# A change to a kernel

A Trainium2 kernel in raw Bass. Each change is traced through the code before it is run; then its result is given, and at the end why.

## The inputs

From the reference program:

~~~python
kernel_name = 'mk_adaln_ffn_d1_seqx_r4_1ecc4f'
~~~

The reference program's inputs, by name, type and shape:

~~~text
x: float32 [8, 256, 1024]
itok_B_2_6: int32 [8]
L0_cond_W_gate: float32 [2752, 1024]
L0_cond_W_up: float32 [2752, 1024]
L0_cond_W_down: float32 [1024, 2752]
L0_cond_A_gate: float32 [1, 16, 16, 1024]
L0_cond_B_gate: float32 [1, 16, 2752, 16]
L0_cond_A_up: float32 [1, 16, 16, 1024]
L0_cond_B_up: float32 [1, 16, 2752, 16]
L0_cond_A_down: float32 [1, 16, 16, 2752]
L0_cond_B_down: float32 [1, 16, 1024, 16]
L0_ffn_W_gate: float32 [1024, 8]
L0_ffn_b_gate: float32 [8]
L0_ffn_W_e: float32 [8, 1024, 1024]
L0_ffn_b_e: float32 [8, 1024]
~~~

## The kernel

This version passes the check below. Parts that the changes do not touch are left out, as marked.

~~~python
from contextlib import ExitStack
import concourse.bass as bass
from concourse import mybir
F32 = mybir.dt.float32
F32R = mybir.dt.float32r
BF16 = mybir.dt.bfloat16
I32 = mybir.dt.int32
U32 = mybir.dt.uint32
ALU = mybir.AluOpType
ACT = mybir.ActivationFunctionType
AX = mybir.AxisListType
T = 2048
H = 1024
F = 2752
NG = 4
NC = 22
# ... lines 17 to 24 stand in the diff
         (0, 6): S2 + 17, (0, 7): S2 + 18, (1, 0): S2 + 19, (1, 1): S2 + 20, (1, 2): S2 + 21}
class Jobs:
    def __init__(self):
        self.jobs = []
    def add(self, key, fn, *args):
        self.jobs.append((key, len(self.jobs), fn, args))
    def run(self, eng):
        for _, _, fn, args in sorted(self.jobs, key=lambda j: j[:2]):
# ... lines 33 to 37 left out
def unit_down(g, h, j):
    return g * NU + S2 + 11 * h + j
# ... lines 40 to 54 left out
def build(nc, xp, xn, wp, agu, bgu, bdn, itok, wgt, wgb, bg, we, be, cst_f, cst_i, ident_d, ut_d, out):
    pieces = piece_list()
    at = {p: i for i, p in enumerate(pieces)}
    LT = [(12 + t, h, t % 2) for h in range(2) for t in range(4)]
    LT_AT = {(q, h): m for m, (q, h, _) in enumerate(LT)}
    NP = len(pieces)
    ctx = ExitStack()
    with ctx:
        def sb(name, shape, dt):
            return ctx.enter_context(nc.sbuf_tensor(name, shape, dt))
        def sem(name):
            return ctx.enter_context(nc.semaphore(name))
# ... lines 67 to 70 left out
        RN = LO + 2 * LA
        R = sb("R", [128, RN], F32R)
        ring = sb("ring", [128, RW * 2048], F32R)
        TT = sb("TT", [96, 3, 512], F32R)
        raw = sb("raw", [128, RW, 1024], F32)
        AB = sb("AB", [128, 2240], F32)
        braw = AB[0:96, 0:1024].rearrange("p (a n) -> p a n", a=2)
        araw = AB[:, 1024:2240].rearrange("p (a n) -> p a n", a=2)
        ybuf = sb("ybuf", [128, 4, 1024], F32)
        sbuf2 = sb("sbuf2", [128, 4, 512], F32)
        ytp = sb("ytp", [128, 1024], F32)
        ident = sb("ident", [128, 128], F32)
        ut = sb("ut", [128, 256], BF16)
        cf = sb("cf", [128, 352], F32)
        ci = sb("ci", [128, 32], F32)
        wg_s = sb("wg_s", [128, 8, 8], F32)
        bg_s = sb("bg_s", [128, 8], F32)
        Lp = sb("Lp", [128, 2, 4, 8], F32)
        Lg = sb("Lg", [128, 16, 8], F32)
        mx = sb("mx", [128, 16, 8], F32)
        mi = sb("mi", [128, 16, 8], U32)
        lorai = sb("lorai", [128, 8], I32)
        loraf = sb("loraf", [128, 8], F32)
# ... lines 94 to 102 stand in the diff
        PS = ctx.enter_context(nc.psum_tensor("PS", [128, 8, 512], F32))
        def x_t(part, k):
            return R[:, XO + part * 4096 + k * 512: XO + part * 4096 + (k + 1) * 512]
        def act_t(c, part):
            o = AO + c * 1024 + part * 512
            return R[:, o:o + 512]
        def b_t(slot):
            return R[0:96, BO + slot * 512: BO + (slot + 1) * 512]
        def a_t(b):
            return R[:, LO + b * LA: LO + (b + 1) * LA]
        def ring_t(n, part):
            o = (n % RW) * 2048 + part * 1024
            return ring[:, o:o + 1024]
# ... lines 116 to 118 left out
        s_w0, s_w0h, s_w0l = sem("s_w0"), sem("s_w0h"), sem("s_w0l")
        s_c = sem("s_c")
        s_cb = sem("s_cb")
        s_init = sem("s_init")
        s_idx = sem("s_idx")
        s_raw = [sem(f"s_raw{i}") for i in range(RW)]
        s_hi, s_lo = sem("s_hi"), sem("s_lo")
        s_pe = sem("s_pe")
        s_silu, s_a, s_ah = sem("s_silu"), sem("s_a"), sem("s_ah")
        s_act, s_u21 = sem("s_act"), sem("s_u21")
        s_braw = [sem("s_braw0"), sem("s_braw1")]
        s_bh, s_bl = sem("s_bh"), sem("s_bl")
        s_ar, s_lh, s_ll = sem("s_ar"), sem("s_lh"), sem("s_ll")
# ... lines 132 to 138 stand in the diff
        s_x0 = sem("s_x0")
# ... lines 140 to 145 stand in the diff
        s_bias, s_zc, s_ba = sem("s_bias"), sem("s_zc"), sem("s_ba")
        s_gd = [sem(f"s_gd{i}") for i in range(3)]
        s_tp, s_tc, s_tlo = sem("s_tp"), sem("s_tc"), sem("s_tlo")
        s_blk, s_zr, s_sc = sem("s_blk"), sem("s_zr"), sem("s_sc")
# ... lines 150 to 159 stand in the diff
        block = ctx.enter_context(nc.Block())
        def logit_unit(o):
            return 2 * (o // 3)
        @block.sync
        def _(sp):
            def load(i):
                kind, a, b = pieces[i]
                if i >= RW:
                    sp.wait_ge(s_lo, i - RW + 1)
                if kind == "x":
                    src = xp[a * 4 + b]
                elif kind == "w":
                    src = wp[b]
                else:
                    src = we[a, b]
                sp.dma_start(raw[:, i % RW, :], src).then_inc(s_raw[i % RW], 16)
# ... lines 176 to 179 left out
                return "w", g + 1, logit_unit(4 * (s - 2) + 3) + 7
            def load_wb(n):
                if n >= 2:
                    sp.wait_ge(s_lm, 4 * (n - 1))
                sp.dma_start(ytp[:, (n % 2) * 512:(n % 2) * 512 + 512],
# ... lines 185 to 195 stand in the diff
                             be[ex].partition_broadcast(128)).then_inc(s_bias, 16)
            sp.dma_start(raw[:, 0, 0:512], wp[0][:, 0:512]).then_inc(s_w0, 16)
            load(1)
            sp.dma_start(raw[:, 0, 512:1024], wp[0][:, 512:1024]).then_inc(s_raw[0], 16)
            sp.dma_start(lorai[:, :], itok.partition_broadcast(128)).then_inc(s_c, 16)
            sp.dma_start(ci[:, :], cst_i).then_inc(s_c, 16)
            load(2)
            for dst, src in ((ident[:, :], ident_d), (ut[:, :], ut_d), (cf[:, :], cst_f), (wg_s[:, :, :], wgt),
                             (bg_s[:, :], bg.partition_broadcast(128))):
                sp.dma_start(dst, src).then_inc(s_cb, 16)
# ... lines 206 to 217 left out
        def ioa(ap):
            return bass.IndirectOffsetOnAxis(ap=ap, axis=0)
        def gather_a(e, g):
            if g == 0:
                e.wait_ge(s_idx, 3)
            else:
                e.wait_ge(s_ll, 2 * g)
            for b in range(2):
                e.indirect_dma_start(out=araw[:, b, :], out_offset=None, in_=agu,
                                     in_offset=ioa(idx_a[:, 2 * g + b:2 * g + b + 1])).then_inc(s_ar, 16)
        def gather_b(e, g, i):
# ... lines 229 to 231 left out
            if i < NC:
                for b in range(2):
                    e.indirect_dma_start(out=braw[:, n % 2, b * 256:(b + 1) * 256], out_offset=None, in_=bgu,
                                         in_offset=ioa(idx_b[0:96, 2 * g + b, i:i + 1])).then_inc(s_braw[n % 2], 16)
            else:
                h, b = divmod(i - NC, 2)
                e.indirect_dma_start(out=braw[:, n % 2, :], out_offset=None, in_=bdn,
                                     in_offset=ioa(idx_d[0:96, 2 * g + b, h:h + 1])).then_inc(s_braw[n % 2], 16)
        def braw_value(n):
            return 16 * sum(2 if m % 26 < NC else 1 for m in range(n % 2, n + 1, 2))
        def b_use(g, i):
            if i < NC:
                return unit_up(g, i)
            return unit_down(g, (i - NC) // 2, 10)
        def store_y(e, g, h, t0, t1):
            e.wait_ge(s_ya, 4 * g + 2 * h + (t1 + 1) // 2)
# ... lines 248 to 254 stand in the diff
                e.dma_start(out[T:T + 128, :], xn[0:128, :]).then_inc(s_x0, 16)
        for g in range(NG):
            pool.add(g * NU - 30, gather_a, g)
            for i in range(26):
                n = g * 26 + i
                p2 = n - 2
                pool.add(b_use(p2 // 26, p2 % 26) - 6 if n >= 2 else -20, gather_b, g, i)
            pool.add(g * NU + 10, lambda e, g=g: (e.wait_ge(s_pe, g * NU + 6), copy_x(e, g)))
            pool.add(g * NU + NU - 11, store_y, g, 0, 0, 4)
            if g < NG - 1:
                pool.add(g * NU + NU - 0.5, store_y, g, 1, 0, 4)
# ... lines 266 to 302 stand in the diff
        act = Jobs()
        dve = Jobs()
        def arrived(e, i):
            e.wait_ge(s_raw[i % RW], 16 * (i // RW + 1))
        def piece_dst(i, part):
# ... lines 308 to 317 left out
        def split_hi(e, i):
            kind, a, b = pieces[i]
            if i == 0:
                e.wait_ge(s_w0, 16)
                e.activation(ring_t(0, 0)[:, 0:512], raw[:, 0, 0:512], ACT.Copy).then_inc(s_w0h, 1)
                return
            if i == 1:
                arrived(e, 1)
                e.activation(piece_dst(1, 0), raw[:, 1, :], ACT.Copy).then_inc(s_w0h, 1)
                arrived(e, 0)
                e.activation(ring_t(0, 0)[:, 512:1024], raw[:, 0, 512:1024], ACT.Copy).then_inc(s_hi, 2)
# ... lines 329 to 338 left out
            e.activation(piece_dst(i, 0), raw[:, i % RW, :], ACT.Copy).then_inc(s_hi, 1)
        def split_lo(e, i):
            if i == 0:
                e.wait_ge(s_w0h, 1)
                e.tensor_tensor(ring_t(0, 1)[:, 0:512], raw[:, 0, 0:512], ring_t(0, 0)[:, 0:512],
                                ALU.subtract).then_inc(s_w0l, 1)
                return
            if i == 1:
                e.wait_ge(s_w0h, 2)
                e.tensor_tensor(piece_dst(1, 1), raw[:, 1, :], piece_dst(1, 0), ALU.subtract).then_inc(s_w0l, 1)
                e.wait_ge(s_hi, 2)
                e.tensor_tensor(ring_t(0, 1)[:, 512:1024], raw[:, 0, 512:1024], ring_t(0, 0)[:, 512:1024],
                                ALU.subtract).then_inc(s_lo, 2)
                return
            e.wait_ge(s_hi, i + 1)
            e.tensor_tensor(piece_dst(i, 1), raw[:, i % RW, :], piece_dst(i, 0), ALU.subtract).then_inc(s_lo, 1)
# ... lines 355 to 367 left out
        def a_hi(e, g):
            e.wait_ge(s_ar, 32 * (g + 1))
            e.wait_ge(s_init, 1)
            e.wait_ge(s_ba, 1)
            if g:
                e.wait_ge(s_pe, unit_down(g - 1, 0, 1) + 1)
            for b in range(2):
                e.activation(grp(a_t(b), 0), araw[:, b, :].rearrange("p (q m) -> p q m", m=16),
                             ACT.Copy).then_inc(s_lh, 1)
        def a_lo(e, g):
            for b in range(2):
                e.wait_ge(s_lh, 2 * g + b + 1)
                e.tensor_tensor(grp(a_t(b), 16), araw[:, b, :].rearrange("p (q m) -> p q m", m=16),
                                grp(a_t(b), 0), ALU.subtract).then_inc(s_ll, 1)
        def b_hi(e, n):
# ... lines 383 to 385 left out
            e.activation(b_t(n % 2), braw[:, n % 2, :], ACT.Copy).then_inc(s_bh, 1)
        def b_lo(e, n):
            e.wait_ge(s_bh, n + 1)
            m = b_t(n % 2)[32:64, :]
            e.tensor_tensor(m, braw[32:64, n % 2, :], m, ALU.subtract).then_inc(s_bl, 1)
# ... lines 391 to 396 left out
        def t_lo(e, g):
            e.wait_ge(s_th, 6 * g + 4)
            for q in range(2):
                e.scalar_tensor_tensor(out=TT[64:96, q, :], in0=PS[32 * q:32 * q + 32, 2, :], scalar=0.5,
                                       in1=TT[0:32, q, :], op0=ALU.mult, op1=ALU.subtract).then_inc(s_tl, 1)
        def td_hi(e, g):
            e.wait_ge(s_t, 2 * g + 2)
            for r in range(2):
                e.activation(TT[32 * r:32 * r + 32, 2, :], PS[0:32, 4, :], ACT.Copy, scale=0.5).then_inc(s_th, 1)
        def td_lo(e, g):
            e.wait_ge(s_th, 6 * g + 6)
            e.scalar_tensor_tensor(out=TT[64:96, 2, :], in0=PS[0:32, 4, :], scalar=0.5, in1=TT[0:32, 2, :],
                                   op0=ALU.mult, op1=ALU.subtract).then_inc(s_tl, 1)
        def silu(e, g, c):
# ... lines 411 to 414 left out
            bank = 2 * (c % 2)
            if c < NC - 1:
                e.activation(sbuf2[:, c % 2, :], PS[:, bank, :], ACT.Silu).then_inc(s_silu, 1)
            else:
                e.wait_ge(s_act, n)
                e.activation(sbuf2[0:64, c % 2, :], PS[0:64, bank, :], ACT.Silu).then_inc(s_silu, 1)
                e.activation(sbuf2[0:64, 2, :], PS[64:128, bank, :], ACT.Copy).then_inc(s_u21, 1)
        def gated(e, g, c):
            n = g * NC + c
            e.wait_ge(s_silu, n + 1)
            if n >= 2:
                e.wait_ge(s_act, n - 1)
            if c < NC - 1:
                e.wait_ge(s_pe, unit_up(g, c) + 1)
                e.tensor_tensor(sbuf2[:, 2 + c % 2, :], sbuf2[:, c % 2, :], PS[:, 2 * (c % 2) + 1, :],
                                ALU.mult).then_inc(s_a, 1)
            else:
                e.wait_ge(s_u21, g + 1)
                e.tensor_tensor(sbuf2[0:64, 2 + c % 2, :], sbuf2[0:64, c % 2, :], sbuf2[0:64, 2, :],
                                ALU.mult).then_inc(s_a, 1)
        def act_hi(e, g, c):
# ... lines 436 to 438 left out
            e.activation(act_t(c, 0)[0:p, :], sbuf2[0:p, 2 + c % 2, :], ACT.Copy).then_inc(s_ah, 1)
        def act_lo(e, g, c):
# ... lines 441 to 446 left out
            e.tensor_tensor(dst, sbuf2[0:p, 2 + c % 2, :], act_t(c, 0)[0:p, :], ALU.subtract).then_inc(s_act, 1)
        def y_out(e, g, h, tt, s):
            if tt < 3:
                e.wait_ge(s_z, g * 6 + h * 3 + tt + 1)
            else:
                e.wait_ge(s_pe, unit_down(g, h, 10) + 1)
            if g and h == 0:
                e.wait_ge(s_yst, 32 * g)
                e.wait_ge(s_lm, 64 * g)
            dst = ybuf[:, tt, h * 512:(h + 1) * 512]
            if s is s_ya:
                e.activation(dst, PS[:, 4 * h + tt, :], ACT.Copy).then_inc(s, 1)
            else:
                e.tensor_copy(dst, PS[:, 4 * h + tt, :]).then_inc(s, 1)
        def lt_copy(e, m):
            q, h, slot = LT[m]
            e.wait_ge(s_lt, m + 1)
            if m >= 2:
                e.wait_ge(s_lg, m - 1)
            e.activation(ytp[:, slot * 512:(slot + 1) * 512], PS[:, slot, :], ACT.Copy).then_inc(s_lc, 1)
# ... lines 467 to 475 left out
        def choice(e, g):
            e.wait_ge(s_L, 4 * (g + 1) if g < NG - 1 else 18)
            ts = slice(4 * g, 4 * g + 4)
            ids = mi[:, ts, 0:2].rearrange("p t (s o) -> p s t o", o=1)
            e.tensor_tensor(oh[:, :, ts, :], io8.rearrange("p (a b e) -> p a b e", a=1, b=1).to_broadcast([128, 2, 4, 8]),
                            ids.to_broadcast([128, 2, 4, 8]), ALU.is_equal).then_inc(s_oe, 1)
            e.wait_ge(s_oe, g + 1)
            e.tensor_tensor(msk[:, ts, :], oh[:, 0, ts, :], oh[:, 1, ts, :], ALU.add).then_inc(s_m, 1)
        def l_step(e, g, o):
# ... lines 485 to 494 left out
            e.tensor_tensor_reduce(out=PS[:, 5 + n % 3, :], in0=ybuf[:, tt, h * 512:(h + 1) * 512],
                                   in1=ytp[:, (s % 2) * 512:(s % 2) * 512 + 512], scale=1.0, scalar=0.0,
                                   op0=ALU.mult, op1=ALU.add, accum_out=Lp[:, h, tt, x:x + 1]).then_inc(s_lm, 1)
# ... lines 498 to 542 left out
        for q in range(12, 16):
            act.add(unit_down(NG - 1, 1, q - 11) + 0.06, lt_copy, LT_AT[q, 0])
            act.add(unit_down(NG - 1, 1, 10) + 0.2, lt_copy, LT_AT[q, 1])
            if q % 2:
                dve.add(unit_down(NG - 1, 1, 10) + 0.3, l_add, q - 1)
# ... lines 548 to 558 stand in the diff
                e.wait_ge(s_blk, b)
            tp = PS[:, 2 * (b % 2):2 * (b % 2) + 2, :].rearrange("p a n -> p (a n)")
            e.wait_ge(s_tlo, b)
            e.activation(ytp[:, :], tp, ACT.Copy)
            e.activation(ring_t(b % 2, 0), tp, ACT.Copy).then_inc(s_tc, 1)
        def blk_out(e, b):
            e.wait_ge(s_blk, b + 2)
            if b >= 2:
                e.wait_ge(s_sc, 16 * (b - 1))
            z = PS[:, 4 + 2 * (b % 2):6 + 2 * (b % 2), :]
            y = sbuf2[:, 2 * (b % 2):2 * (b % 2) + 2, :]
            e.activation(y, z, ACT.Copy).then_inc(s_zc, 1)
            e.wait_ge(s_ba, b + 2)
# ... lines 572 to 578 stand in the diff
            elif b < NB:
                with e.If(used > b):
                    fn(*args)
        @block.gpsimd
        def _(e):
            e.memset(R[:, LO:LO + LA].bitcast(F32), 0.0).then_inc(s_init, 1)
# ... lines 585 to 609 stand in the diff
                n[0] += 1
                ins.then_inc(s_v, 1)
                e.wait_ge(s_v, n[0])
            return link
        def adapter_rows(e):
            link = linker(e, 0)
            e.wait_ge(s_c, 32)
            link(e.tensor_copy(loraf[:, :], lorai[:, :]))
            link(e.scalar_tensor_tensor(out=idx_a[:, :], in0=loraf[:, :], scalar=128.0,
                                        in1=ci[:, 24:25].to_broadcast([128, 8]), op0=ALU.mult, op1=ALU.add))
            l3 = loraf[:, :].rearrange("p (b o) -> p b o", o=1)
            link(e.scalar_tensor_tensor(out=idx_b[:, :, :], in0=l3.to_broadcast([128, 8, NC]), scalar=352.0,
                                        in1=cB.rearrange("p (o c) -> p o c", o=1).to_broadcast([128, 8, NC]),
                                        op0=ALU.mult, op1=ALU.add))
            e.scalar_tensor_tensor(out=idx_d[:, :, :], in0=l3.to_broadcast([128, 8, 2]), scalar=32.0,
# ... lines 625 to 643 stand in the diff
                                 tri.rearrange("p (e j) -> p e j", j=8), ALU.mult))
            link(e.tensor_reduce(RT[:, 392:408], cmp2, AX.X, ALU.add))
# ... lines 646 to 651 stand in the diff
            with nc.allow_low_precision(reason="whole numbers under 2^13"):
                link(e.tensor_reduce(posi[:, 0, :].rearrange("p (s t) -> p s t", s=2), at_row, AX.X, ALU.add))
# ... lines 654 to 694 stand in the diff
                    i = at[("e", ex, k)]
                    arrived(e, i)
                    link(e.tensor_copy(s_w_t(ex, k, 0), raw[:, i % RW, :]))
                    e.tensor_tensor(s_w_t(ex, k, 1), raw[:, i % RW, :], s_w_t(ex, k, 0), ALU.subtract).then_inc(s_lo, 1)
        @block.tensor
        def _(e):
            def mm3(out_, hi, lo, whi, wlo, start, stop=False):
# ... lines 702 to 704 left out
            def lora_in(g):
                e.wait_ge(s_ll, 2 * g + 2)
# ... lines 707 to 722 left out
            def first(g, c, q):
                n = g * NU + 2 * c + q
                bank = 2 * (c % 2) + q
                m0 = g * NC + c
                e.wait_ge(*((s_w0l, 1) if n == 0 else (s_lo, at[("w", g, 2 * c + q)] + 1)))
# ... lines 728 to 738 left out
                for k in range(8):
# ... lines 740 to 742 left out
                    elif c == 0 and q == 0 and k % 2 == 0:
                        e.wait_ge(s_lo, at[("x", g, k // 2)] + 1)
# ... lines 745 to 747 left out
                if c == NC - 1:
                    lora_out(g, c, bank, 0, False)
                    lora_out(g, c, bank, 1, True).then_inc(s_pe, 1)
# ... lines 751 to 756 left out
                else:
                    lora_out(g, c, bank, q, True).then_inc(s_pe, 1)
            def lora_down_in(g, c):
                e.wait_ge(s_act, g * NC + c + 1)
                if c == 0 and g:
                    e.wait_ge(s_ya, 4 * g)
                for part in range(2 if c < NC - 1 else 1):
                    for b in range(2):
                        m = e.matmul(PS[:, 4, b * 256:(b + 1) * 256], a_t(b)[:, (16 + c) * 32:(16 + c) * 32 + 128],
                                     act_t(c, part)[:, b * 256:(b + 1) * 256],
                                     start=(c == 0 and part == 0 and b == 0), stop=(c == NC - 1),
                                     skip_group_check=True)
                if c == NC - 1:
                    m.then_inc(s_t, 1)
            def down(g, h, j):
                n = unit_down(g, h, j)
                e.wait_ge(s_lo, at[("w", g, n - g * NU)] + 1)
                e.wait_ge(s_act, g * NC + 2 * j + 2 if h == 0 else g * NC + NC)
                if j == 0 and h == 0:
                    e.wait_ge(s_a, g * NC + NC - 1)
                if j == 0 and h == 1:
# ... lines 778 to 783 stand in the diff
                    o = PS[:, 4 * h + tt, :]
                    ts = slice(tt * 128, (tt + 1) * 128)
                    whi, wlo = (x[:, cc * 512:(cc + 1) * 512] for x in w)
                    if c < NC - 1:
                        return mm3(o, act_t(c, 0)[:, ts], act_t(c, 1)[:, ts], whi, wlo, start=(c == 0))
# ... lines 789 to 799 left out
                e.wait_ge(s_bl, g * 26 + NC + 2 * h + 2)
# ... lines 801 to 811 left out
            def logit_turn(m):
# ... lines 813 to 822 left out
                i.then_inc(s_lt, 1)
            def logit_sum(m):
# ... lines 825 to 827 left out
                for k in range(4):
                    i = e.matmul(PS[:, 2 + (q - 12) // 2, col:col + 8],
                                 ytp[:, slot * 512 + k * 128:slot * 512 + (k + 1) * 128], wg_s[:, 4 * h + k, :],
                                 start=(k == 0 and h == 0 and q % 2 == 0), stop=(k == 3 and h == 1),
                                 skip_group_check=True)
                i.then_inc(s_lg, 1)
            for g in range(NG):
                for c in range(NC):
                    first(g, c, 0)
                    if c < NC - 1:
                        first(g, c, 1)
                    if c:
                        lora_down_in(g, c - 1)
                for h in range(2):
                    for j in range(11):
# ... lines 843 to 848 stand in the diff
                            if 2 <= j <= 5:
                                logit_sum(LT_AT[10 + j, 0])
            last = [LT_AT[12 + t, 1] for t in range(4)]
            logit_turn(last[2])
            logit_sum(last[1])
# ... lines 854 to 900 stand in the diff
                    e.wait_ge(s_tc, b + 1)
                    e.wait_ge(s_tlo, b + 1)
                e.wait_ge(s_lo, ready)
                if b >= 2:
                    e.wait_ge(s_zc, b - 1)
                def products(ks):
                    for k in ks:
                        kk = slice(k * 128, (k + 1) * 128)
# ... lines 909 to 915 stand in the diff
                if b < 31:
                    turn(b + 1)
# ... lines 918 to 924 stand in the diff
def tables():
    import numpy as np
    p = np.arange(128)
# ... lines 928 to 934 stand in the diff
    cf[:, 144:208] = (e[None, :] < e[:, None]).reshape(-1)
    cf[:, 208:336] = np.arange(128)
    cf[:, 336] = 2049 + p
    ci = np.zeros((128, 32), np.float32)
    ci[:, 0:22] = ((p % 16) * 22)[:, None] + np.arange(22)
    ci[:, 22:24] = ((p % 16) * 2)[:, None] + np.arange(2)
    ci[:, 24] = p
    ut = np.concatenate([(p[:, None] < p[None, :]), np.ones((128, 128), bool)], 1)
    return cf, ci, np.eye(128, dtype=np.float32), ut
def kernel(**inputs):
# ... lines 945 to 967 left out
    bgt, but, bdt = (A["L0_cond_B_" + n][0].transpose(0, 2, 1) for n in ("gate", "up", "down"))
    z = np.zeros((16, 16, 64), np.float32)
    bgt = np.concatenate([bgt, z], 2).reshape(16, 16, 22, 1, 128)
    but = np.concatenate([but[:, :, :2688], z, but[:, :, 2688:]], 2).reshape(16, 16, 22, 1, 128)
# ... lines 972 to 976 left out
    cf, ci, ident, ut = tables()
# ... lines 978 to 990 left out
~~~

## The check

Each version is built for the chip and then run in the instruction-level simulator with its race detector on. The run must end, and the outputs must be finite and agree with the reference within bounds. A version can fail by a data race, a semaphore race, a deadlock, NaN or inf, wrong values, a read of memory that it has not written, or a refusal by the build. The simulator fills memory that was never written with NaN and refuses most reads of bytes that still belong to an earlier tile.

## Change 1, to the kernel above

~~~diff
--- before.py
+++ after.py
@@ -17,8 +17,8 @@
 NU = 65
 S2 = 43
 NE = 8
-NB = 39
-NBP = 40
+ET = 12
+NB = 41
 RW = 3
 XAT = [S2 + 4, S2 + 7, S2 + 10, S2 + 13]
 EARLY = {(0, 0): S2 + 3, (0, 1): S2 + 5, (0, 2): S2 + 7, (0, 3): S2 + 9, (0, 4): S2 + 15, (0, 5): S2 + 16,
@@ -94,9 +94,9 @@
         idx_a = sb("idx_a", [128, 8], U32)
         idx_b = sb("idx_b", [128, 8, NC], U32)
         idx_d = sb("idx_d", [128, 8, 2], U32)
-        gidx = sb("gidx", [128, NBP], U32)
-        sidx = sb("sidx", [128, NBP], U32)
-        meta = sb("meta", [128, 128], I32)
+        gidx = sb("gidx", [128, NB], U32)
+        sidx = sb("sidx", [128, NB], U32)
+        meta = sb("meta", [128, 136], I32)
         msk = sb("msk", [128, 16, 8], BF16)
         oh = sb("oh", [128, 2, 16, 8], BF16)
         posi = sb("posi", [128, 3, 32], U32)
@@ -132,7 +132,7 @@
         s_t, s_th, s_tl = sem("s_t"), sem("s_th"), sem("s_tl")
         s_z = sem("s_z")
         s_ya, s_yd = sem("s_ya"), sem("s_yd")
-        s_yst = sem("s_yst")
+        s_yst, s_y0, s_y1 = sem("s_yst"), sem("s_y0"), sem("s_y1")
         s_lt, s_lc, s_lg, s_L = sem("s_lt"), sem("s_lc"), sem("s_lg"), sem("s_L")
         s_wb = [sem("s_wb0"), sem("s_wb1")]
         s_lm = sem("s_lm")
@@ -140,6 +140,8 @@
         s_v = sem("s_v")
         s_m = sem("s_m")
         s_rk = sem("s_rk")
+        s_ep, s_er, s_ee = sem("s_ep"), sem("s_er"), sem("s_ee")
+        s_ge = [sem("s_ge0"), sem("s_ge1")]
         s_oe, s_pos, s_ob = sem("s_oe"), sem("s_pos"), sem("s_ob")
         s_f, s_f0, s_f1 = sem("s_f"), sem("s_f0"), sem("s_f1")
         s_oh, s_pm, s_meta = sem("s_oh"), sem("s_pm"), sem("s_meta")
@@ -150,10 +152,10 @@
         y_d = nc.dram_tensor("y_scratch", (T, H), F32).ap()
         tok1 = cf[:, 0:16]
         io8 = cf[:, 16:24]
-        io40 = cf[:, 24:64]
         thr = cf[:, 64:80]
         tri = cf[:, 80:208]
         io128 = cf[:, 208:336]
+        io_b = io128[:, 0:NB]
         dump = cf[:, 336:337]
         cB = ci[:, 0:22]
         cD = ci[:, 22:24]
@@ -185,11 +187,12 @@
                              wgb[n % 16].partition_broadcast(128)).then_inc(s_wb[n % 2], 16)
             def load_bias(ex):
                 if ex < 2:
+                    sp.wait_ge(s_ee, 2)
                     sp.wait_ge(s_ll, 2 * NG)
                     sp.wait_ge(s_bl, 26 * NG)
                 else:
                     sp.wait_ge(s_meta, 1)
-                    sp.wait_ge(s_ba, sp.value_load(meta[0:1, 118 + ex:119 + ex], min_val=1, max_val=NB + 1))
+                    sp.wait_ge(s_ba, sp.value_load(meta[0:1, 3 * NB + ex - 2:3 * NB + ex - 1], min_val=1, max_val=NB + 1))
                 if ex:
                     sp.wait_ge(s_bias, 16 * ex)
                 sp.dma_start(AB[:, (ex % 2) * 1024:(ex % 2) * 1024 + 1024],
@@ -248,7 +251,7 @@
             e.wait_ge(s_yd, 4 * g + 2 * h + t1 // 2)
             cols = slice(h * 512, (h + 1) * 512)
             e.dma_start(y_d[g * 512 + t0 * 128:g * 512 + t1 * 128, cols].rearrange("(t p) n -> p t n", p=128),
-                        ybuf[:, t0:t1, cols]).then_inc(s_yst, 16)
+                        ybuf[:, t0:t1, cols]).then_inc(s_yst if t1 - t0 == 4 else s_y1 if t0 else s_y0, 16)
         def copy_x(e, g):
             e.dma_start(out[g * 512:(g + 1) * 512, :], xn[g * 512:(g + 1) * 512, :]).then_inc(s_x0, 16)
             if g == 0:
@@ -266,37 +269,53 @@
             else:
                 for t in range(4):
                     pool.add(g * NU + NU - 0.5, store_y, g, 1, t, t + 1)
-        OB = ring[:, 0:1280].rearrange("p (s t b) -> p s t b", s=2, b=NBP)
-        OR = ring[:, 1280:1280 + 4096].rearrange("p (q r) -> p q r", r=128)
+        flat = ybuf[:, :, :].rearrange("p a n -> p (a n)")
+        RT = flat[:, 0:672]
+        OR = flat[:, 672:2720].bitcast(BF16).rearrange("p (q r) -> p q r", r=128)
+        OB = flat[:, 2720:2720 + 32 * NB].bitcast(BF16).rearrange("p (s t a b) -> p s t a b", s=2, t=16, a=2)
         def block_hots(e):
             for s in range(2):
                 e.wait_ge(s_pos, s + 1)
-                e.tensor_tensor(OB[:, s], OB[:, s], tok1.rearrange("p (t b) -> p t b", b=1)
-                                .to_broadcast([128, 16, NBP]), ALU.mult).then_inc(s_ob, 1)
+                e.tensor_tensor(OB[:, s, :, 1], OB[:, s, :, 0], tok1[:, 0:1].rearrange("p (t b) -> p t b", b=1)
+                                .to_broadcast([128, 16, NB]), ALU.mult).then_inc(s_ob, 1)
+                e.wait_ge(s_ob, 2 * s + 1)
+                e.tensor_tensor(OB[:, s, :, 0], OB[:, s, :, 0], thr.rearrange("p (t b) -> p t b", b=1)
+                                .to_broadcast([128, 16, NB]), ALU.mult).then_inc(s_ob, 1)
         def gather_y(e, b):
-            if b == 0:
-                e.wait_ge(s_yst, 16 * (2 * NG + 3))
+            if b < 2:
+                e.wait_ge(s_ee, 2)
+                e.wait_ge(s_act, NG * NC)
+                e.wait_ge(s_yst, 16 * 2 * (NG - 1))
+                e.indirect_dma_start(out=early_y(b), out_offset=None, in_=y_d,
+                                     in_offset=ioa(gidx[:, b:b + 1])).then_inc(s_ge[b], 16)
+                return
+            if b == 2:
                 e.wait_ge(s_pm, 2)
-                e.wait_ge(s_x0, 16 * (NG + 1))
-                e.wait_ge(s_lt, 8)
-            if b >= 3:
+            if b >= 5:
                 e.wait_ge(s_tp, b - 2)
             e.indirect_dma_start(out=ybuf[:, b % 3, :], out_offset=None, in_=y_d,
                                  in_offset=ioa(gidx[:, b:b + 1])).then_inc(s_gd[b % 3], 16)
+        def early_y(b):
+            return sbuf2[:, 2 * b:2 * b + 2, :].rearrange("p a n -> p (a n)")
+        pool.add(unit_down(NG - 1, 0, 5), lambda e: (gather_y(e, 0), gather_y(e, 1)))
         def y_lo(e, b):
             e.wait_ge(s_tc, b + 1)
             e.tensor_tensor(ring_t(b % 2, 1), ytp[:, :], ring_t(b % 2, 0), ALU.subtract).then_inc(s_tlo, 1)
         def add_bias(e, b):
-            side = e.value_load(meta[0:1, b:b + 1], min_val=0, max_val=1)
-            ready = e.value_load(meta[0:1, 80 + b:81 + b], min_val=16, max_val=16 * NE)
+            side, ready = 0, 16
+            if b >= 2:
+                side = e.value_load(meta[0:1, b:b + 1], min_val=0, max_val=1)
+                ready = e.value_load(meta[0:1, 2 * NB + b:2 * NB + b + 1], min_val=16, max_val=16 * NE)
             e.wait_ge(s_zc, b + 1)
             e.wait_ge(s_bias, ready)
             z = sbuf2[:, 2 * (b % 2):2 * (b % 2) + 2, :].rearrange("p a n -> p (a n)")
-            e.tensor_tensor(z, z, AB[:, bass.ds(e.snap(side * 1024), 1024)], ALU.add).then_inc(s_ba, 1)
+            e.tensor_tensor(z, z, AB[:, bass.ds(e.snap(side * 1024), 1024)] if b >= 2 else AB[:, 0:1024], ALU.add).then_inc(s_ba, 1)
         def scatter(e, b):
             e.wait_ge(s_zr, b + 1)
             if b:
                 e.wait_ge(s_sc, 16 * b)
+            else:
+                e.wait_ge(s_x0, 16 * (NG + 1))
             e.indirect_dma_start(out=out, out_offset=ioa(sidx[:, b:b + 1]),
                                  in_=sbuf2[:, 2 * (b % 2):2 * (b % 2) + 2, :].rearrange("p a n -> p (a n)"),
                                  in_offset=None, compute_op=ALU.add).then_inc(s_sc, 16)
@@ -548,11 +567,10 @@
         dve.add(unit_down(NG - 1, 1, 10) + 0.31, choice, NG - 1)
         def blk_hi(e, b):
             if b == 0:
-                e.wait_ge(s_pm, 2)
                 e.wait_ge(s_f, 1)
-                e.activation(ring_t(0, 0)[:, 0:512], PS[:, 0, :], ACT.Copy).then_inc(s_f0, 1)
+                e.activation(ring_t(0, 0)[:, 0:512], PS[:, 6, :], ACT.Copy).then_inc(s_f0, 1)
                 e.wait_ge(s_tp, 1)
-                e.activation(ring_t(0, 0)[:, 512:1024], PS[:, 1, :], ACT.Copy).then_inc(s_tc, 1)
+                e.activation(ring_t(0, 0)[:, 512:1024], PS[:, 7, :], ACT.Copy).then_inc(s_tc, 1)
                 return
             e.wait_ge(s_tp, b + 1)
             if b >= 2:
@@ -572,7 +590,7 @@
             e.activation(y, y, ACT.Relu, scale=0.5).then_inc(s_zr, 1)
         def blocks_in_use(e):
             e.wait_ge(s_meta, 1)
-            return e.value_load(meta[0:1, 127:128], min_val=32, max_val=NB)
+            return e.value_load(meta[0:1, 3 * NB + 7:3 * NB + 8], min_val=32, max_val=NB)
         def when(e, used, b, fn, *args):
             if b < 32:
                 fn(*args)
@@ -585,25 +603,30 @@
             e.memset(R[:, LO + LA:RN].bitcast(F32), 0.0).then_inc(s_ba, 1)
             pool.run(e)
             block_hots(e)
+            y_lo(e, 1)
+            add_bias(e, 0)
+            scatter(e, 0)
+            for b in range(2, 4):
+                gather_y(e, b)
             used = blocks_in_use(e)
-            for b in range(3):
-                gather_y(e, b)
-            for b in range(NB):
+            for b in range(1, NB):
                 when(e, used, b + 1, y_lo, e, b + 1)
                 when(e, used, b + 3, gather_y, e, b + 3)
                 when(e, used, b, add_bias, e, b)
                 when(e, used, b, scatter, e, b)
-            e.wait_ge(s_sc, e.value_load(meta[0:1, 126:127], min_val=16 * 32, max_val=16 * NB))
+            e.wait_ge(s_sc, e.value_load(meta[0:1, 3 * NB + 6:3 * NB + 7], min_val=16 * 32, max_val=16 * NB))
         @block.scalar
         def _(e):
             act.run(e)
+            blk_hi(e, 0)
+            blk_hi(e, 1)
+            blk_out(e, 0)
             used = blocks_in_use(e)
-            for b in range(NB):
+            for b in range(2, NB):
                 when(e, used, b, blk_hi, e, b)
                 if b:
                     when(e, used, b - 1, blk_out, e, b - 1)
             when(e, used, NB - 1, blk_out, e, NB - 1)
-        RT = ytp
         def linker(e, n):
             n = [n]
             def link(ins):
@@ -625,19 +648,77 @@
                                    in1=cD.rearrange("p (o c) -> p o c", o=1).to_broadcast([128, 8, 2]),
                                    op0=ALU.mult, op1=ALU.add).then_inc(s_idx, 3)
         dve.add(-5.435, adapter_rows)
+        e_or = AB[:, 1024:1792].bitcast(BF16).rearrange("p (t r) -> p t r", r=128)
+        e_ob = AB[:, 1792:1816].bitcast(BF16).rearrange("p (t a b) -> p t a b", t=ET, a=2)
+        e_before = AB[:, 1820:1834]
+        e_rank = AB[:, 1834:1846]
+        e_pm = AB[:, 1846:1860]
+        short = loraf[:, 0:1]
+        def rows_of(e, link, pm_a, pm_b, pm, lo, hi):
+            n = hi - lo
+            link(e.tensor_copy(pm[:, 0:n], pm_a))
+            link(e.tensor_tensor(pm[:, 0:n], pm[:, 0:n], pm_b, ALU.add))
+            e.tensor_scalar(gidx[:, lo:hi], pm[:, 0:n], -1.0, 0.0, ALU.add, ALU.max)
+            link(e.tensor_scalar(pm[:, n:2 * n], pm[:, 0:n], 0.0, dump, ALU.is_equal, ALU.mult))
+            link(e.scalar_tensor_tensor(out=sidx[:, lo:hi], in0=pm[:, 0:n], scalar=-1.0, in1=pm[:, n:2 * n],
+                                        op0=ALU.add, op1=ALU.add))
+        def early_hots(e):
+            link = linker(e, 3)
+            e.wait_ge(s_ll, 2 * NG)
+            e.wait_ge(s_ep, 1)
+            link(e.memset(e_before, 0.0))
+            for t in range(ET):
+                link(e.tensor_tensor(e_before[:, t + 1:t + 2], e_before[:, t:t + 1], PS[:, 5, t:t + 1], ALU.add))
+            link(e.tensor_scalar(short, e_before[:, ET:ET + 1], -1.0, 256.0, ALU.mult, ALU.add))
+            link(e.tensor_scalar(short, short, 0.0, None, ALU.max))
+            link(e.tensor_tensor(e_rank, e_before[:, 0:ET], PS[:, 5, 16:16 + ET], ALU.add))
+            link(e.scalar_tensor_tensor(out=e_rank, in0=msk[:, 0:ET, 0], scalar=-4096.0, in1=e_rank,
+                                        op0=ALU.mult, op1=ALU.add))
+            with nc.allow_low_precision(reason="whole numbers under 2^13"):
+                link(e.tensor_scalar(posi[:, 0, 0:ET], e_rank, 4096.0, None, ALU.add))
+            e.tensor_scalar(posi[:, 1, 0:ET], posi[:, 0, 0:ET], 7, None, ALU.logical_shift_right)
+            link(e.tensor_scalar(posi[:, 2, 0:ET], posi[:, 0, 0:ET], 127, None, ALU.bitwise_and))
+            for a in range(2):
+                link(e.tensor_tensor(e_ob[:, :, a], io_b[:, 0:2].rearrange("p (o b) -> p o b", o=1).to_broadcast([128, ET, 2]),
+                                     posi[:, 1, 0:ET].rearrange("p (t o) -> p t o", o=1).to_broadcast([128, ET, 2]),
+                                     ALU.is_equal))
+            e.tensor_tensor(e_ob[:, :, 0], e_ob[:, :, 0],
+                            thr[:, 0:ET].rearrange("p (t b) -> p t b", b=1).to_broadcast([128, ET, 2]), ALU.mult)
+            link(e.tensor_tensor(e_ob[:, :, 1], e_ob[:, :, 1],
+                                 tok1[:, 0:1].rearrange("p (t b) -> p t b", b=1).to_broadcast([128, ET, 2]), ALU.mult))
+            e.tensor_tensor(e_or, io128.rearrange("p (o r) -> p o r", o=1).to_broadcast([128, ET, 128]),
+                            posi[:, 2, 0:ET].rearrange("p (t o) -> p t o", o=1).to_broadcast([128, ET, 128]),
+                            ALU.is_equal).then_inc(s_ee, 1)
+        E_LINKS = 3 + 1 + ET + 5 + 1 + 2 + 1
+        def early_rows(e):
+            e.wait_ge(s_ep, 2)
+            rows_of(e, linker(e, E_LINKS), PS[:, 5, 32:34], PS[:, 5, 34:36], e_pm, 0, 2)
+            e.tensor_copy(e_pm[:, 4:5], e_pm[:, 0:1]).then_inc(s_ee, 1)
+        dve.add(unit_down(NG - 1, 0, 1) + 0.62, early_hots)
+        dve.add(unit_down(NG - 1, 0, 4) + 0.62, early_rows)
         @block.vector
         def _(e):
             dve.run(e)
-            link = linker(e, 3)
+            link = linker(e, E_LINKS + 4)
             def bc(ap, shape):
                 return ap.to_broadcast(shape)
+            e.wait_ge(s_f0, 1)
+            e.tensor_tensor(ring_t(0, 1)[:, 0:512], PS[:, 6, :], ring_t(0, 0)[:, 0:512], ALU.subtract).then_inc(s_f1, 1)
+            e.wait_ge(s_tc, 1)
+            e.tensor_tensor(ring_t(0, 1)[:, 512:1024], PS[:, 7, :], ring_t(0, 0)[:, 512:1024],
+                            ALU.subtract).then_inc(s_tlo, 1)
             e.wait_ge(s_rk, 1)
+            e.wait_ge(s_yst, 16 * (2 * NG - 1))
+            e.wait_ge(s_y0, 16)
             rk = PS[:, 0, 0:136].rearrange("p (t e) -> p t e", e=8)
             cmp1 = RT[:, 256:384].rearrange("p (e j) -> p e j", j=16)
             cmp2 = RT[:, 256:384].rearrange("p (e j) -> p e j", j=8)
-            nb = RT[:, 384:392]
+            nb = RT[:, 660:668]
             cb, cbx = RT[:, 392:400], RT[:, 400:408]
-            link(e.tensor_tensor(cmp1, bc(rk[:, 16, :].rearrange("p (e o) -> p e o", o=1), [128, 8, 16]),
+            n_e = RT[:, 384:392]
+            e.tensor_copy(n_e, rk[:, 16, :])
+            link(e.tensor_tensor(n_e[:, 0:1], rk[:, 16, 0:1], short, ALU.add))
+            link(e.tensor_tensor(cmp1, bc(n_e.rearrange("p (e o) -> p e o", o=1), [128, 8, 16]),
                                  bc(thr.rearrange("p (o j) -> p o j", o=1), [128, 8, 16]), ALU.is_gt))
             link(e.tensor_reduce(nb, cmp1, AX.X, ALU.add))
             link(e.tensor_tensor(cmp2, bc(nb.rearrange("p (o j) -> p o j", o=1), [128, 16, 8]),
@@ -646,6 +727,7 @@
             R2 = RT[:, 408:536].rearrange("p (t e) -> p t e", e=8)
             link(e.scalar_tensor_tensor(out=R2, in0=bc(cbx.rearrange("p (o e) -> p o e", o=1), [128, 16, 8]),
                                         scalar=128.0, in1=rk[:, 0:16, :], op0=ALU.mult, op1=ALU.add))
+            link(e.tensor_scalar(R2[:, ET:16, 0], R2[:, ET:16, 0], short, None, ALU.add))
             at_row = RT[:, 0:256].rearrange("p (s t e) -> p s t e", s=2, e=8)
             link(e.tensor_tensor(at_row, oh[:, :, :, :], bc(R2.rearrange("p (o t) e -> p o t e", o=1), [128, 2, 16, 8]),
                                  ALU.mult))
@@ -654,41 +736,34 @@
             e.tensor_scalar(posi[:, 1, :], posi[:, 0, :], 7, None, ALU.logical_shift_right)
             link(e.tensor_scalar(posi[:, 2, :], posi[:, 0, :], 127, None, ALU.bitwise_and))
             for q in range(0, 32, 8):
+                if q == 0:
+                    e.wait_ge(s_y1, 48)
                 if q % 16 == 0:
-                    e.tensor_tensor(OB[:, q // 16], bc(io40.rearrange("p (o b) -> p o b", o=1), [128, 16, NBP]),
-                                    bc(posi[:, 1, q:q + 16].rearrange("p (t o) -> p t o", o=1), [128, 16, NBP]),
+                    e.tensor_tensor(OB[:, q // 16, :, 0], bc(io_b.rearrange("p (o b) -> p o b", o=1), [128, 16, NB]),
+                                    bc(posi[:, 1, q:q + 16].rearrange("p (t o) -> p t o", o=1), [128, 16, NB]),
                                     ALU.is_equal).then_inc(s_pos, 1)
                 e.tensor_tensor(OR[:, q:q + 8, :], bc(io128.rearrange("p (o r) -> p o r", o=1), [128, 8, 128]),
                                 bc(posi[:, 2, q:q + 8].rearrange("p (q o) -> p q o", o=1), [128, 8, 128]),
                                 ALU.is_equal).then_inc(s_oh, 1)
-            eb = RT[:, 672:712]
-            cm2 = RT[:, 0:320].rearrange("p (b e) -> p b e", e=8)
-            link(e.tensor_tensor(cm2, bc(io40.rearrange("p (b o) -> p b o", o=1), [128, NBP, 8]),
-                                 bc(cb.rearrange("p (o e) -> p o e", o=1), [128, NBP, 8]), ALU.is_ge))
+            eb = RT[:, 536:577]
+            cm2 = RT[:, 0:8 * NB].rearrange("p (b e) -> p b e", e=8)
+            link(e.tensor_tensor(cm2, bc(io_b.rearrange("p (b o) -> p b o", o=1), [128, NB, 8]),
+                                 bc(cb.rearrange("p (o e) -> p o e", o=1), [128, NB, 8]), ALU.is_ge))
             link(e.tensor_reduce(eb, cm2, AX.X, ALU.add))
             link(e.tensor_scalar(eb, eb, 7.0, None, ALU.min))
-            link(e.tensor_copy(meta[:, 80:80 + NBP], eb))
-            link(e.tensor_scalar(meta[:, 0:NBP], meta[:, 80:80 + NBP], 1, None, ALU.bitwise_and))
-            link(e.tensor_scalar(meta[:, 80:80 + NBP], eb, 16.0, 16.0, ALU.mult, ALU.add))
-            link(e.tensor_scalar(meta[:, NBP:2 * NBP], eb, 8.0, float(NP - 56), ALU.mult, ALU.add))
-            link(e.tensor_scalar(meta[:, 126:127], cb[:, 7:8], 16.0, None, ALU.mult))
-            link(e.tensor_copy(meta[:, 127:128], cb[:, 7:8]))
-            e.tensor_scalar(meta[:, 120:126], cb[:, 0:6], 1.0, None, ALU.add).then_inc(s_meta, 1)
+            link(e.tensor_copy(meta[:, 2 * NB:3 * NB], eb))
+            link(e.tensor_scalar(meta[:, 0:NB], meta[:, 2 * NB:3 * NB], 1, None, ALU.bitwise_and))
+            link(e.tensor_scalar(meta[:, 2 * NB:3 * NB], eb, 16.0, 16.0, ALU.mult, ALU.add))
+            link(e.tensor_scalar(meta[:, NB:2 * NB], eb, 8.0, float(NP - 56), ALU.mult, ALU.add))
+            link(e.tensor_scalar(meta[:, 3 * NB + 6:3 * NB + 7], cb[:, 7:8], 16.0, None, ALU.mult))
+            link(e.tensor_copy(meta[:, 3 * NB + 7:3 * NB + 8], cb[:, 7:8]))
+            e.tensor_scalar(meta[:, 3 * NB:3 * NB + 6], cb[:, 0:6], 1.0, None, ALU.add).then_inc(s_meta, 1)
             e.wait_ge(s_rk, 2)
-            pm1, isz = RT[:, 712:752], RT[:, 752:792]
-            PM = PS[:, 1, 0:NBP]
-            e.tensor_scalar(gidx[:, :], PM, -1.0, 0.0, ALU.add, ALU.max).then_inc(s_pm, 1)
-            e.tensor_scalar(pm1, PM, -1.0, None, ALU.add)
-            link(e.tensor_scalar(isz, PM, 0.0, dump, ALU.is_equal, ALU.mult))
-            e.tensor_tensor(sidx[:, :], pm1, isz, ALU.add).then_inc(s_pm, 1)
-            e.wait_ge(s_f0, 1)
-            e.tensor_tensor(ring_t(0, 1)[:, 0:512], PS[:, 0, :], ring_t(0, 0)[:, 0:512], ALU.subtract).then_inc(s_f1, 1)
-            e.wait_ge(s_tc, 1)
-            e.tensor_tensor(ring_t(0, 1)[:, 512:1024], PS[:, 1, :], ring_t(0, 0)[:, 512:1024],
-                            ALU.subtract).then_inc(s_tlo, 1)
+            rows_of(e, link, PS[:, 1, 2:NB], PS[:, 1, NB + 2:2 * NB], RT[:, 577:655], 2, NB)
+            e.tensor_copy(RT[:, 656:657], RT[:, 577:578]).then_inc(s_pm, 2)
             for ex in range(1, NE):
                 if ex >= 2:
-                    e.wait_ge(s_blk, e.value_load(meta[0:1, 118 + ex:119 + ex], min_val=1, max_val=NB + 1))
+                    e.wait_ge(s_blk, e.value_load(meta[0:1, 3 * NB + ex - 2:3 * NB + ex - 1], min_val=1, max_val=NB + 1))
                 for k in range(8):
                     if (ex, k) in EARLY:
                         continue
@@ -778,6 +853,8 @@
                     e.wait_ge(s_tl, 3 * g + 3)
                     if g:
                         e.wait_ge(s_lm, 64 * g)
+                    if g == NG - 1:
+                        e.wait_ge(s_ee, 2)
                 w = [ring_t(n, 0), ring_t(n, 1)]
                 def part(tt, cc):
                     c = 2 * j + cc
@@ -843,6 +920,17 @@
                         down(g, h, j)
                         if h == 0 and j == 0:
                             lora_down_in(g, NC - 1)
+                        if g == NG - 1 and h == 0 and j == 1:
+                            e.wait_ge(s_m, NG - 1)
+                            e.matmul(PS[:, 5, 0:ET], ut[:, 128:256], msk[:, 0:ET, 0], start=True, stop=True)
+                            e.matmul(PS[:, 5, 16:16 + ET], ut[:, 0:128], msk[:, 0:ET, 0],
+                                     start=True, stop=True).then_inc(s_ep, 1)
+                        if g == NG - 1 and h == 0 and j == 4:
+                            e.wait_ge(s_ee, 1)
+                            for t in range(ET):
+                                m = e.matmul(PS[:, 5, 32:36], e_or[:, t, :], e_ob[:, t].rearrange("p a b -> p (a b)"),
+                                             start=(t == 0), stop=(t == ET - 1))
+                            m.then_inc(s_ep, 1)
                         if g == NG - 1 and h == 1:
                             if 1 <= j <= 4:
                                 logit_turn(LT_AT[11 + j, 0])
@@ -854,47 +942,49 @@
             logit_turn(last[3])
             logit_sum(last[2])
             logit_sum(last[3])
-            def keep_warm(n):
-                for _ in range(n):
-                    e.matmul(PS[:, 5, 0:256], ut[:, 0:128], ut[:, :], start=True, stop=True)
-            keep_warm(12)
-            e.wait_ge(s_m, 4)
-            rk = PS[:, 0, 0:136].rearrange("p (t e) -> p t e", e=8)
-            for t in range(16):
-                n_ = 16 - t
-                e.matmul(rk[:, t + 1:17, :], ut[:, 128:256],
-                         msk[:, t:t + 1, :].to_broadcast([128, n_, 8]), start=(t == 0), stop=False,
-                         skip_group_check=True)
-            e.matmul(rk[:, 0:16, :], ut[:, 0:128], msk[:, :, :], start=False, stop=True,
-                     skip_group_check=True).then_inc(s_rk, 1)
-            keep_warm(50)
-            for q in range(32):
-                if q % 16 == 0:
-                    e.wait_ge(s_ob, q // 16 + 1)
-                if q % 8 == 0:
-                    e.wait_ge(s_oh, q // 8 + 1)
-                m = e.matmul(PS[:, 1, 0:NBP], OR[:, q, :], OB[:, q // 16, q % 16, :], start=(q == 0), stop=(q == 31))
-            m.then_inc(s_rk, 1)
             def turn(b):
-                e.wait_ge(s_gd[b % 3], 16 * (b // 3 + 1))
-                if b >= 2:
+                if b < 2:
+                    e.wait_ge(s_ge[b], 16)
+                    src = early_y(b)
+                else:
+                    e.wait_ge(s_gd[b % 3], 16 * ((b - 2) // 3 + 1))
                     e.wait_ge(s_tc, b - 1)
+                    src = ybuf[:, b % 3, :]
+                bank = 2 * (b % 2) if b else 6
                 for k in range(8):
-                    m = e.transpose(PS[:, 2 * (b % 2) + k // 4, (k % 4) * 128:(k % 4 + 1) * 128],
-                                    ybuf[:, b % 3, k * 128:(k + 1) * 128], ident[:, :])
+                    m = e.transpose(PS[:, bank + k // 4, (k % 4) * 128:(k % 4 + 1) * 128],
+                                    src[:, k * 128:(k + 1) * 128], ident[:, :])
                     if b == 0 and k == 0:
                         m.then_inc(s_blk, 1)
                     if b == 0 and k == 3:
                         m.then_inc(s_f, 1)
                 m.then_inc(s_tp, 1)
-            used = blocks_in_use(e)
-            keep_warm(35)
-            turn(0)
-            keep_warm(8)
+            def ranks():
+                e.wait_ge(s_m, 4)
+                rk = PS[:, 0, 0:136].rearrange("p (t e) -> p t e", e=8)
+                for t in range(16):
+                    n_ = 16 - t
+                    e.matmul(rk[:, t + 1:17, :], ut[:, 128:256],
+                             msk[:, t:t + 1, :].to_broadcast([128, n_, 8]), start=(t == 0), stop=False,
+                             skip_group_check=True)
+                e.matmul(rk[:, 0:16, :], ut[:, 0:128], msk[:, :, :], start=False, stop=True,
+                         skip_group_check=True).then_inc(s_rk, 1)
+            def table():
+                for q in range(32):
+                    if q % 16 == 0:
+                        e.wait_ge(s_ob, q // 8 + 2)
+                    if q % 8 == 0:
+                        e.wait_ge(s_oh, q // 8 + 1)
+                    m = e.matmul(PS[:, 1, 0:2 * NB], OR[:, q, :], OB[:, q // 16, q % 16].rearrange("p a b -> p (a b)"),
+                                 start=(q == 0), stop=(q == 31))
+                m.then_inc(s_rk, 1)
             def one(b):
-                side = e.value_load(meta[0:1, b:b + 1], min_val=0, max_val=1)
-                ready = e.value_load(meta[0:1, NBP + b:NBP + b + 1], min_val=NP - 56, max_val=NP)
-                off = e.snap(side * 16384)
+                if b >= 2:
+                    side = e.value_load(meta[0:1, b:b + 1], min_val=0, max_val=1)
+                    ready = e.value_load(meta[0:1, NB + b:NB + b + 1], min_val=NP - 56, max_val=NP)
+                    off = e.snap(side * 16384)
+                else:
+                    off, ready = 0, at["e", 0, 7] + 1
                 if b == 0:
                     e.wait_ge(s_f1, 1)
                 else:
@@ -909,7 +999,11 @@
                         hi, lo = ring_t(b % 2, 0)[:, kk], ring_t(b % 2, 1)[:, kk]
                         for n in range(2):
                             o = PS[:, 4 + 2 * (b % 2) + n, :]
-                            w = [R[:, bass.ds(off + (k * 2048 + p * 1024 + n * 512), 512)] for p in range(2)]
+                            w0 = k * 2048 + n * 512
+                            if b < 2:
+                                w = [R[:, w0 + p * 1024:w0 + p * 1024 + 512] for p in range(2)]
+                            else:
+                                w = [R[:, bass.ds(off + (w0 + p * 1024), 512)] for p in range(2)]
                             m = mm3(o, hi, lo, w[0], w[1], start=(k == 0), stop=(k == 7))
                     return m
                 products(range(4))
@@ -918,7 +1012,13 @@
                 if b == 0:
                     e.wait_ge(s_tlo, 1)
                 products(range(4, 8)).then_inc(s_blk, 1)
-            for b in range(NB):
+            turn(0)
+            ranks()
+            one(0)
+            table()
+            one(1)
+            used = blocks_in_use(e)
+            for b in range(2, NB):
                 if b >= 31:
                     when(e, used, b + 1, turn, b + 1)
                 when(e, used, b, one, b)
@@ -928,7 +1028,6 @@
     cf = np.zeros((128, 352), np.float32)
     cf[:, 0:16] = 128 * np.arange(16) + p[:, None] + 1
     cf[:, 16:24] = np.arange(8)
-    cf[:, 24:64] = np.arange(40)
     cf[:, 64:80] = 128 * np.arange(16)
     e = np.arange(8)
     cf[:, 80:144] = (e[None, :] <= e[:, None]).reshape(-1)
~~~

### Trace

1. The diff, hunk by hunk.
 - NB becomes 41 and ET becomes 12. gidx and sidx take 41 columns and meta 136.
 - Semaphores s_y0, s_y1, s_ep, s_er, s_ee and s_ge are added.
 - load_bias and the meta indices move, and the last stores are split by semaphore.
 - RT, OR and OB move from ytp and ring into ybuf.
 - block_hots writes two halves. gather_y(0) and gather_y(1) go early into sbuf2. scatter(0) takes over the s_x0 wait.
 - Block 0 transposes into banks 6 and 7.
 - early_hots and early_rows run on DVE, with PE matmuls in bank 5 and scratch in AB[1024:1860].
 - The tail order becomes turn(0), ranks, one(0), table, one(1).

2. Sizes. RT is flat 0:672, OR is 672:2720 (2048 words, 4096 bf16 = 32·128), and OB is 32·41 = 1312 words ending at 4032, under 4096. In AB, e_or has 768 words = 12·128 bf16, e_ob has 24 words = 48 bf16, and e_before, e_rank and e_pm follow without overlap. Meta's last column is 3·41+7 = 130, under 136. In RT, eb is 536:577, pm is 577:655 = 2·39, and nb is 660:668. The spaces fit.

3. Link counter. adapter_rows leaves s_v at 3. early_hots links 1 memset, 12 sums, 5 steps through posi 0, 1, 2 and 1, giving 25 = E_LINKS. rows_of links four times, so the tail starts at 29 = E_LINKS + 4. The counter agrees.

4. Bank 5 at g=3, h=0, j=1. Could l_step of group 2 (PS[:, 5 + n % 3]) or y_out(2,1,1) still be there? PE does `e.wait_ge(s_m, NG - 1)`. choice(2) waits `s_L` 12, whose tiles need those l_steps, and these read ybuf after y_out. That closes it. The second matmul group waits s_ee 1, after DVE read columns 0:28. down(3,1,0) waits s_ee 2, after early_rows read 32:36. The two start=True matmuls write disjoint columns and nothing accumulates across them; the Trainium skill's PSUM page says first_mm clears bits and not data.

5. Can PE and DVE block each other there? early_hots (key offset 44.62) needs s_ep 1 from j=1; PE at j=4 needs s_ee 1; early_rows (47.62) needs s_ep 2; h=1 needs s_ee 2. That is acyclic provided choice(2) is queued before. Its key is in left-out lines. Its inputs end near logit_unit(63) = 42, which fits.

6. Arithmetic. Unrouted tokens get rank + 4096, so their block is at least 32 and matches nothing. Routed ones with rank under 256 fall in blocks 0 or 1. short = max(256 − count12, 0) is added to the expert-0 total and to tiles 12..15, so later tokens start at 256 or above. The total is at most 4096+256 = 34·128, plus 7 partial blocks, giving 41 = NB. Splitting a token as 128t plus p+1 keeps both exact in bf16 (1920 and 128). rows_of copies one PSUM half and then adds the other, so each instruction has one PSUM input. Table columns 2:41 and 43:82 match the 82-column product.

7. Early gathers. Is group 0..2 data in y_d? `s_yst` ≥ 96 counts six stores; the seventh (offset 54) is issued behind the gather (offset 48) on pool, so only those six can meet it. Indices name tokens below 1536 or row 0. Stores of group 3 touch rows 1536 and up, disjoint by value. A detector that charged the whole of y_d to an indirect read would object; nothing shows that. sbuf2 is free, since s_act 88 means every act_lo has read it. blk_out(0) overwrites slots 0 and 1 only after s_blk 2, behind turn(0); blk_out(1) needs s_blk 3, behind turn(1).

8. AB reuse. e_or overlays araw; `e.wait_ge(s_ll, 2 * NG)` closes it. load_bias(1) waits s_ee 2, by which PE has read e_or and DVE has finished e_pm. load_bias(2) waits for cb[0]+1, at least 3 on s_ba, so add_bias(0) and (1) are done.

9. ybuf reuse. RT lies in tile 0: s_rk 1 follows the logit turns, s_yst 112 covers seven full stores, and s_y0 covers tile 0 of h=1. OR and OB cross tiles 0..3 and wait s_y1 48, the three remaining stores. gather_y(2) and (3) overwrite OR and RT only after s_pm 2, which follows s_rk 2 and the last RT read. Since s_pm follows the DVE store waits, those gathers also see all of y_d.

10. PSUM at the tail. turn(0) uses banks 6 and 7, evacuated before logit_turn(last[3]) can read ybuf. one(0) uses 4 and 5. turn(1) uses 2 and 3, after ranks waited s_m 4, hence after the l_adds. one(1) reuses 6 and 7 after s_tc 2 and s_tlo 2. turn(2) overwrites 0 and 1 only once its gather, behind s_pm 2, has landed, and DVE's reads precede s_pm.

11. Progress. turn(0) gives s_f, then ACT f0, then DVE f1, then one(0) with turn(1). ACT blk_hi(1) gives s_tc 2; pool y_lo(1) gives s_tlo 2. Before that pool passes block_hots: s_ob reaches 4, and table waits 2 at q=0 and 4 at q=16. blk_out(0) gives s_zc 1, then add_bias(0) takes s_ba to 2, then s_zr, then scatter(0), which waits s_x0 80 = five copies. The copy after rows_of raises s_pm, gathers 2 and 3 run, and turn(2) completes inside one(1). turn(5) waits s_gd[2] 32, the second use; gather 5 waits s_tp 3. No cycle.

12. n_e: `e.tensor_copy(n_e, rk[:, 16, :])` then a linked write of n_e[:, 0:1] with no wait between. Is it a race? It is write after write, with no read of n_e in the second. The PSUM page gives the VectorE queue as strict FIFO, and the link holds back the reader. The Trainium skill's Vector engine page measured stale data only for read after write on one engine, so some doubt stays.

13. Forecast: no certain fault appears. The riskiest new access is the early gather of y_d beside later stores, closed by s_yst 96 and disjoint rows; next is the n_e overwrite. A pass is expected.

Verdict before the run: it passes the check (chance of passing: 70 in 100).

### Result

The version failed with a data race.

~~~text
RaceCondition: Single-core race (core 0)
WRITE(ybuf) without proper synchronization with prior op WRITE(ybuf) which is DVE instruction #1074, but this WRITE is only synchronized with DVE instructions through #1071.
Prior Instruction I-7551 : DVE TensorCopy wait:S[s_y0]>=16 out=[dt.float32@ybuf_set+384:[[4096, 128], [1, 8]]] in=[dt.float32@PS_set+128:[[4096, 128], [1, 8]]] 
Current Instruction I-7552 : DVE TensorTensor out=[dt.float32@ybuf_set+384:[[4096, 128], [1, 1]]] in=[dt.float32@PS_set+128:[[4096, 128], [1, 1]], dt.float32@loraf_set:[[8, 128], [1, 1]]] op=AluOpType.add  update:S[s_v]++1
~~~

## Trying a fix

Step 12 named this pair. I-7551, `e.tensor_copy(n_e, rk[:, 16, :])`, writes eight words at ybuf+384; I-7552, `link(e.tensor_tensor(n_e[:, 0:1], ...))`, rewrites the first. DVE is #1074, known through #1071. FIFO issue is no completion wait: the overwrite needs one, which linking the copy supplies.

~~~diff
--- before.py
+++ after.py
@@ -717,5 +717,5 @@
             cb, cbx = RT[:, 392:400], RT[:, 400:408]
             n_e = RT[:, 384:392]
-            e.tensor_copy(n_e, rk[:, 16, :])
+            link(e.tensor_copy(n_e, rk[:, 16, :]))
             link(e.tensor_tensor(n_e[:, 0:1], rk[:, 16, 0:1], short, ALU.add))
             link(e.tensor_tensor(cmp1, bc(n_e.rearrange("p (e o) -> p e o", o=1), [128, 8, 16]),
~~~

The linked copy raises s_v to 30 and DVE waits for it before overwriting n_e[:, 0:1]. The tail uses one running linker, so later counts each move by one with it and start at the same 29. The other unlinked DVE pairs of the change write disjoint columns. The run had reached the tail, so the early gather and the stores raised no complaint. Unrun parts, from the table to the scatters, may hide another fault; a pass is likelier. Chance of passing: 77 in 100.

The patched version passed the check.

The run confirms that the wait before the overwrite of `n_e[:, 0:1]` was what was missing and that nothing after it fails the check; the patched version was not run on a chip. The link orders the two writes and takes back nothing else of the change. The forecast's "the stores raised no complaint" is too wide: the first run's waits cover the seven full stores and tile 0's, not the other three.

## Why change 1 failed

The rule comes from the message: two writes of one byte on the Vector engine need a wait or an explicit drain between them, and program order does not count. Before the change no such pair existed here: `cmp1` read `rk[:, 16, :]` straight from PSUM.

Harm on a chip is unclear. The Trainium skill's Vector engine page denies that the pipe's emptying is a visibility fence, but its measured failures are reads after writes.

The trace in hindsight. Step 12 went wrong. It found the exact pair and asked "Is it a race?", then leaned to no because "It is write after write, with no read of n_e in the second". It took a strict FIFO queue as enough to order the two writes. The check lists a data race as a failure and makes no exception for two writes on the Vector engine.

The printed code gave the test. In `rows_of`, the unlinked `gidx` write is followed by a write to another tensor, `pm[:, n:2 * n]`; in `early_hots`, the unlinked `posi[:, 1, 0:ET]` is followed by `posi[:, 2, 0:ET]`. The `n_e` copy is an unlinked op whose successor overlaps its output, and in the patched version it is linked.

Step 13 repeated the error by ranking this place second and forecasting a pass. The recounts of step 2 (4032, column 130) and step 3 (25, then 29) hold.

To carry over. When a change leaves two Vector instructions with no completion wait between them, intersect their output ranges as well as output with input. An overlap of two Vector writes with no wait or explicit drain between them fails this race check, even though both are on one engine.
